# Ordering of reused scratch memory in the GNN kernel: table setup on VectorE, ScalarE's entry to the first round, and the SAGE running means

A Trainium2 kernel in raw Bass, reviewed for correctness before it was run.

## The reference

~~~python
import numpy as np
import jax
import jax.numpy as jnp
def _softmax(x, axis=-1):
    return jax.nn.softmax(x, axis=axis)
def _gelu(x):
    return jax.nn.gelu(x, approximate=True)
def _silu(x):
    return jax.nn.silu(x)
def _sigmoid(x):
    return jax.nn.sigmoid(x)
def _layernorm(x, axis=-1, eps=1e-05):
    m = jnp.mean(x, axis=axis, keepdims=True)
    v = jnp.var(x, axis=axis, keepdims=True)
    return (x - m) / jnp.sqrt(v + eps)
def _scatter_add(tgt, idx, src, axis=0):
    return tgt.at[idx].add(src)
def _segment_sum(src, seg, n):
    return jax.ops.segment_sum(src, seg, n)
kernel_name = 'mk_gnn_resnorm_d4_gnn_r64_5554bc'
def setup_inputs(seed: int=0):
    np.random.seed(seed)
    _w = jnp.asarray
    def _rec_inputs():
        import jax
        import jax.numpy as jnp
        _gk = jax.random.key(seed)
        x = -0.000202 + 1 * jax.random.normal(jax.random.fold_in(_gk, 1), (100000, 128), jnp.float32)
        src = jax.random.randint(jax.random.fold_in(_gk, 2), (50000,), 0, 100000, jnp.int32)
        dst = jnp.minimum((100000 * jax.random.uniform(jax.random.fold_in(_gk, 3), (50000,)) ** 2.0).astype(jnp.int32), 99999)
        _o = jnp.argsort(dst, stable=True)
        src = src[_o]
        dst = dst[_o]
        edge_attr_10 = 0.000254407 + 0.99978 * jax.random.normal(jax.random.fold_in(_gk, 12), (50000, 10), jnp.float32)
        edge_weight = jax.random.uniform(jax.random.fold_in(_gk, 14), (50000,), jnp.float32, 0.0, 1)
        return (x, src, dst, edge_attr_10, edge_weight)
    x, src, dst, edge_attr_10, edge_weight = _rec_inputs()
    def _L0_gnn_setup():
        import jax, jax.numpy as jnp
        import numpy as np
        N_NODES = 50000
        N_EDGES = 12500
        D = 128
        H = 128
        def _sage_conv(x, src, dst, W_l, b_l, W_r, n_nodes):
            agg = jax.ops.segment_sum(x[src], dst, num_segments=n_nodes)
            cnt = jax.ops.segment_sum(jnp.ones((src.shape[0],), x.dtype), dst, num_segments=n_nodes)
            mean = agg / jnp.maximum(cnt, 1.0)[:, None]
            out = mean @ W_l + b_l + x @ W_r
            norm = jnp.linalg.norm(out, axis=-1, keepdims=True)
            return out / jnp.maximum(norm, 1e-12)
        key = jax.random.key(seed)
        ks = jax.random.split(key, 8)
        s = 1.0 / np.sqrt(D)
        return {'x': jax.random.normal(ks[0], (N_NODES, D), dtype=jnp.float32), 'edge_index': jax.random.randint(ks[1], (2, N_EDGES), 0, N_NODES, dtype=jnp.int64), 'W1_l': jax.random.normal(ks[2], (D, H), dtype=jnp.float32) * s, 'b1_l': jax.random.normal(ks[3], (H,), dtype=jnp.float32) * s, 'W1_r': jax.random.normal(ks[4], (D, H), dtype=jnp.float32) * s, 'W2_l': jax.random.normal(ks[5], (H, H), dtype=jnp.float32) * s, 'b2_l': jax.random.normal(ks[6], (H,), dtype=jnp.float32) * s, 'W2_r': jax.random.normal(ks[7], (H, H), dtype=jnp.float32) * s}
    _L0_gnn_all = _L0_gnn_setup()
    _L0_gnn_in = {k: v for k, v in _L0_gnn_all.items() if k in ('W1_l', 'b1_l', 'W1_r', 'W2_l', 'b2_l', 'W2_r')}
    del _L0_gnn_all
    def _L1_gnn_setup():
        import jax, jax.numpy as jnp
        import numpy as np
        N_NODES = 50000
        N_EDGES = 9375
        DIM = 128
        N_LAYERS = 4
        key = jax.random.key(seed)
        k_x, k_e, k_wl, k_wr = jax.random.split(key, 4)
        scale = 1.0 / np.sqrt(DIM)
        x = jax.random.normal(k_x, (N_NODES, DIM), dtype=jnp.float32)
        edge_index = jax.random.randint(k_e, (2, N_EDGES), 0, N_NODES, dtype=jnp.int64)
        Wl = jax.random.normal(k_wl, (N_LAYERS, DIM, DIM), dtype=jnp.float32) * scale
        Wr = jax.random.normal(k_wr, (N_LAYERS, DIM, DIM), dtype=jnp.float32) * scale
        b = jnp.zeros((N_LAYERS, DIM), dtype=jnp.float32)
        return {'x': x, 'Wl': Wl, 'Wr': Wr, 'b': b, 'edge_index': edge_index}
    _L1_gnn_all = _L1_gnn_setup()
    _L1_gnn_in = {k: v for k, v in _L1_gnn_all.items() if k in ('Wl', 'Wr', 'b')}
    del _L1_gnn_all
    def _L2_gnn_setup():
        import jax, jax.numpy as jnp
        import numpy as np
        N = 100000
        E = 25000
        DIN = 128
        DOUT = 128
        H = 4
        DS = DOUT // H
        key = jax.random.key(seed)
        ks = jax.random.split(key, 8)
        x = jax.random.normal(ks[0], (N, DIN), dtype=jnp.float32)
        rows = jax.random.randint(ks[1], (E,), 0, N, dtype=jnp.int32)
        cols = jax.random.randint(ks[2], (E,), 0, N, dtype=jnp.int32)
        vals = jnp.ones((E,), dtype=jnp.float32)
        W0 = jax.random.normal(ks[3], (DOUT, DIN), dtype=jnp.float32) * 0.05
        b0 = jax.random.normal(ks[4], (DOUT,), dtype=jnp.float32) * 0.05
        W1 = jax.random.normal(ks[5], (DOUT, DIN), dtype=jnp.float32) * 0.05
        b1 = jax.random.normal(ks[6], (DOUT,), dtype=jnp.float32) * 0.05
        att = jax.random.normal(ks[7], (H, DS), dtype=jnp.float32) * 0.05
        scale = jnp.ones((DOUT,), dtype=jnp.float32)
        offset = jnp.zeros((DOUT,), dtype=jnp.float32)
        return {'x': x, 'rows': rows, 'cols': cols, 'vals': vals, 'W0': W0, 'b0': b0, 'W1': W1, 'b1': b1, 'att': att, 'scale': scale, 'offset': offset}
    _L2_gnn_all = _L2_gnn_setup()
    _L2_gnn_in = {k: v for k, v in _L2_gnn_all.items() if k in ('W0', 'b0', 'W1', 'b1', 'att', 'scale', 'offset')}
    del _L2_gnn_all
    def _L3_gnn_setup():
        import jax, jax.numpy as jnp
        import numpy as np
        N_NODES = 50000
        N_EDGES = 12500
        IN_DIM = 128
        HID = 128
        EDGE_DIM = 10
        BN_EPS = 1e-05
        key = jax.random.key(seed)
        ks = jax.random.split(key, 12)
        s = 0.05
        return {'x': jax.random.normal(ks[0], (N_NODES, IN_DIM), dtype=jnp.float32), 'edge_index': jax.random.randint(ks[1], (2, N_EDGES), 0, N_NODES, dtype=jnp.int32), 'edge_attr': jax.random.normal(ks[2], (N_EDGES, EDGE_DIM), dtype=jnp.float32), 'Wq': jax.random.normal(ks[3], (HID, IN_DIM), dtype=jnp.float32) * s, 'bq': jnp.zeros((HID,), dtype=jnp.float32), 'Wk': jax.random.normal(ks[4], (HID, IN_DIM), dtype=jnp.float32) * s, 'bk': jnp.zeros((HID,), dtype=jnp.float32), 'Wv': jax.random.normal(ks[5], (HID, IN_DIM), dtype=jnp.float32) * s, 'bv': jnp.zeros((HID,), dtype=jnp.float32), 'We': jax.random.normal(ks[6], (HID, EDGE_DIM), dtype=jnp.float32) * s, 'Wskip': jax.random.normal(ks[7], (HID, IN_DIM), dtype=jnp.float32) * s, 'bskip': jnp.zeros((HID,), dtype=jnp.float32), 'gamma': jnp.ones((HID,), dtype=jnp.float32), 'beta': jnp.zeros((HID,), dtype=jnp.float32)}
    _L3_gnn_all = _L3_gnn_setup()
    _L3_gnn_in = {k: v for k, v in _L3_gnn_all.items() if k in ('Wq', 'bq', 'Wk', 'bk', 'Wv', 'bv', 'We', 'Wskip', 'bskip', 'gamma', 'beta')}
    del _L3_gnn_all
    return {'x': x, 'src': src, 'dst': dst, 'edge_attr_10': edge_attr_10, 'edge_weight': edge_weight, 'L0_gnn_W1_l': _L0_gnn_in['W1_l'], 'L0_gnn_b1_l': _L0_gnn_in['b1_l'], 'L0_gnn_W1_r': _L0_gnn_in['W1_r'], 'L0_gnn_W2_l': _L0_gnn_in['W2_l'], 'L0_gnn_b2_l': _L0_gnn_in['b2_l'], 'L0_gnn_W2_r': _L0_gnn_in['W2_r'], 'L1_gnn_Wl': _L1_gnn_in['Wl'], 'L1_gnn_Wr': _L1_gnn_in['Wr'], 'L1_gnn_b': _L1_gnn_in['b'], 'L2_gnn_W0': _L2_gnn_in['W0'], 'L2_gnn_b0': _L2_gnn_in['b0'], 'L2_gnn_W1': _L2_gnn_in['W1'], 'L2_gnn_b1': _L2_gnn_in['b1'], 'L2_gnn_att': _L2_gnn_in['att'], 'L2_gnn_scale': _L2_gnn_in['scale'], 'L2_gnn_offset': _L2_gnn_in['offset'], 'L3_gnn_Wq': _L3_gnn_in['Wq'], 'L3_gnn_bq': _L3_gnn_in['bq'], 'L3_gnn_Wk': _L3_gnn_in['Wk'], 'L3_gnn_bk': _L3_gnn_in['bk'], 'L3_gnn_Wv': _L3_gnn_in['Wv'], 'L3_gnn_bv': _L3_gnn_in['bv'], 'L3_gnn_We': _L3_gnn_in['We'], 'L3_gnn_Wskip': _L3_gnn_in['Wskip'], 'L3_gnn_bskip': _L3_gnn_in['bskip'], 'L3_gnn_gamma': _L3_gnn_in['gamma'], 'L3_gnn_beta': _L3_gnn_in['beta']}
def reference(x, src, dst, edge_attr_10, edge_weight, L0_gnn_W1_l, L0_gnn_b1_l, L0_gnn_W1_r, L0_gnn_W2_l, L0_gnn_b2_l, L0_gnn_W2_r, L1_gnn_Wl, L1_gnn_Wr, L1_gnn_b, L2_gnn_W0, L2_gnn_b0, L2_gnn_W1, L2_gnn_b1, L2_gnn_att, L2_gnn_scale, L2_gnn_offset, L3_gnn_Wq, L3_gnn_bq, L3_gnn_Wk, L3_gnn_bk, L3_gnn_Wv, L3_gnn_bv, L3_gnn_We, L3_gnn_Wskip, L3_gnn_bskip, L3_gnn_gamma, L3_gnn_beta):
    import jax
    import jax.numpy as jnp
    def _L0_gnn_ref(x, edge_index, W1_l, b1_l, W1_r, W2_l, b2_l, W2_r):
        import jax, jax.numpy as jnp
        import numpy as np
        N_NODES = 50000
        N_EDGES = 12500
        D = 128
        H = 128
        def _sage_conv(x, src, dst, W_l, b_l, W_r, n_nodes):
            agg = jax.ops.segment_sum(x[src], dst, num_segments=n_nodes)
            cnt = jax.ops.segment_sum(jnp.ones((src.shape[0],), x.dtype), dst, num_segments=n_nodes)
            mean = agg / jnp.maximum(cnt, 1.0)[:, None]
            out = mean @ W_l + b_l + x @ W_r
            norm = jnp.linalg.norm(out, axis=-1, keepdims=True)
            return out / jnp.maximum(norm, 1e-12)
        src, dst = (edge_index[0], edge_index[1])
        n = x.shape[0]
        h = jax.nn.relu(_sage_conv(x, src, dst, W1_l, b1_l, W1_r, n))
        h = jax.nn.relu(_sage_conv(h, src, dst, W2_l, b2_l, W2_r, n))
        return h
    def _L1_gnn_ref(x, Wl, Wr, b, edge_index):
        import jax, jax.numpy as jnp
        import numpy as np
        N_NODES = 50000
        N_EDGES = 9375
        DIM = 128
        N_LAYERS = 4
        src, dst = (edge_index[0], edge_index[1])
        n = x.shape[0]
        ones = jnp.ones((src.shape[0],), dtype=x.dtype)
        deg = jax.ops.segment_sum(ones, dst, num_segments=n)
        inv_deg = 1.0 / jnp.maximum(deg, 1.0)
        def sage_conv(h, W_l, W_r, bias):
            agg = jax.ops.segment_sum(h[src], dst, num_segments=n) * inv_deg[:, None]
            return jax.nn.relu(agg @ W_l + h @ W_r + bias)
        h = x
        for i in range(Wl.shape[0]):
            h = sage_conv(h, Wl[i], Wr[i], b[i])
        return h
    def _L2_gnn_ref(x, rows, cols, vals, W0, b0, W1, b1, att, scale, offset):
        import jax, jax.numpy as jnp
        import numpy as np
        N = 100000
        E = 25000
        DIN = 128
        DOUT = 128
        H = 4
        DS = DOUT // H
        n = x.shape[0]
        feat_src = (x @ W0.T + b0).reshape(n, H, DS)
        el = jax.nn.leaky_relu(jnp.einsum('nhd,hd->nh', feat_src, att), 0.2)
        el_e = el[cols]
        mx = jax.ops.segment_max(el_e, rows, num_segments=n)
        ev = jnp.exp(el_e - mx[rows]) * vals[:, None]
        denom = jnp.clip(jax.ops.segment_sum(ev, rows, num_segments=n), 1e-10)
        num = jax.ops.segment_sum(ev[:, :, None] * feat_src[cols], rows, num_segments=n)
        feat_aggr = (num / denom[:, :, None]).reshape(n, H * DS)
        feat_self = x @ W1.T + b1
        h = jax.nn.relu(feat_aggr + feat_self)
        mean = h.mean(axis=1, keepdims=True)
        var = h.var(axis=1, keepdims=True)
        return (h - mean) * jax.lax.rsqrt(var + 1e-09) * scale[None, :] + offset[None, :]
    def _L3_gnn_ref(x, edge_index, edge_attr, Wq, bq, Wk, bk, Wv, bv, We, Wskip, bskip, gamma, beta):
        import jax, jax.numpy as jnp
        import numpy as np
        N_NODES = 50000
        N_EDGES = 12500
        IN_DIM = 128
        HID = 128
        EDGE_DIM = 10
        BN_EPS = 1e-05
        N = x.shape[0]
        d = Wq.shape[0]
        src, dst = (edge_index[0], edge_index[1])
        q_all = x @ Wq.T + bq
        k_all = x @ Wk.T + bk
        v_all = x @ Wv.T + bv
        e = edge_attr @ We.T
        q = q_all[dst]
        k = k_all[src] + e
        v = v_all[src] + e
        scale = 1.0 / jnp.sqrt(jnp.asarray(d, dtype=x.dtype))
        alpha = (q * k).sum(-1) * scale
        amax = jax.ops.segment_max(alpha, dst, num_segments=N)
        ex = jnp.exp(alpha - amax[dst])
        denom = jax.ops.segment_sum(ex, dst, num_segments=N)
        w = ex / denom[dst]
        agg = jax.ops.segment_sum(v * w[:, None], dst, num_segments=N)
        out = agg + x @ Wskip.T + bskip
        h = jax.nn.relu(out)
        mean = h.mean(0)
        var = ((h - mean) ** 2).mean(0)
        return gamma * (h - mean) * jax.lax.rsqrt(var + BN_EPS) + beta
    edge_index = jnp.stack([src, dst])
    x = _layernorm(x + _L0_gnn_ref(x, edge_index, L0_gnn_W1_l, L0_gnn_b1_l, L0_gnn_W1_r, L0_gnn_W2_l, L0_gnn_b2_l, L0_gnn_W2_r), axis=-1)
    x = _layernorm(x + _L1_gnn_ref(x, L1_gnn_Wl, L1_gnn_Wr, L1_gnn_b, edge_index), axis=-1)
    x = _layernorm(x + _L2_gnn_ref(x, src, dst, edge_weight, L2_gnn_W0, L2_gnn_b0, L2_gnn_W1, L2_gnn_b1, L2_gnn_att, L2_gnn_scale, L2_gnn_offset), axis=-1)
    x = _layernorm(x + _L3_gnn_ref(x, edge_index, edge_attr_10, L3_gnn_Wq, L3_gnn_bq, L3_gnn_Wk, L3_gnn_bk, L3_gnn_Wv, L3_gnn_bv, L3_gnn_We, L3_gnn_Wskip, L3_gnn_bskip, L3_gnn_gamma, L3_gnn_beta), axis=-1)
    return x
_drawn_inputs = setup_inputs
def setup_inputs(seed=0):
    import zlib
    import numpy as np
    out = dict(_drawn_inputs(seed))
    spreads = {'L1_gnn_b': (0.0, 0.1),
     'L2_gnn_scale': (1.0, 0.2),
     'L2_gnn_offset': (0.0, 0.1),
     'L3_gnn_bq': (0.0, 0.8),
     'L3_gnn_bk': (0.0, 0.8),
     'L3_gnn_bv': (0.0, 0.1),
     'L3_gnn_bskip': (0.0, 0.1),
     'L3_gnn_gamma': (1.0, 0.2),
     'L3_gnn_beta': (0.0, 0.1)}
    factors = {'L0_gnn_W1_l': 3.781, 'L0_gnn_b1_l': 8.0, 'L2_gnn_att': 4.931}
    for name, (base, spread) in spreads.items():
        noise = np.random.default_rng([zlib.crc32(name.encode()), seed]).standard_normal(out[name].shape)
        drawn = base * np.exp(spread * noise) if base else spread * noise
        out[name] = jnp.asarray(drawn.astype(out[name].dtype))
    for name, factor in factors.items():
        out[name] = (out[name] * factor).astype(out[name].dtype)
    return out
~~~

## The kernel before

This version failed with a data race:

~~~text
RaceCondition: Single-core race (core 0)
WRITE(nat_Wk) without proper synchronization with prior op READ(nat_Wk) which is PE instruction #4, but this WRITE is only synchronized with PE instructions through #0.
Prior Instruction I-7251 :  PE Matmult out=[dt.float32@edge_bank1_set+128:[[512, 128], [1, 128]]] in=[dt.float32@ident_set:[[128, 128], [1, 128]], dt.float32@nat_Wk_set:[[128, 128], [1, 128]]] start_tensor_calc=True stop_tensor_calc=True is_transpose=True tile_size=(128, 128) tile_position=(0, 0)  update:S[prep_pe]++1
Current Instruction I-14625 : DVE TensorTensor out=[dt.float32@nat_Wk_set:[[128, 98], [1, 98]]] in=[dt.bfloat16@rest_ones_set:[[128, 98], [1, 98]], dt.float32@ident_set:[[128, 98], [1, 98]]] op=AluOpType.subtract 
~~~

Parts that the change does not touch are left out, as marked.

~~~python
from contextlib import ExitStack
import concourse.bass as bass
from concourse import mybir
F32 = mybir.dt.float32
I32 = mybir.dt.int32
U8 = mybir.dt.uint8
BF16 = mybir.dt.bfloat16
F16 = mybir.dt.float16
ALU = mybir.AluOpType
ACT = mybir.ActivationFunctionType
AX_X = mybir.AxisListType.X
P = 128
RPP = 4
GROUP = P * RPP
UNIT = 2 * GROUP
CPB = 4
BLOCK = P * CPB
BIG = 1e30
LN_EPS = 1e-5
LOW_BITS = 9
DIGITS = 1 << LOW_BITS
REC = 4
# ... lines 23 to 32 left out
def gnn_kernel(nc, io, out):
    N = io["x"].shape[0]
    E = io["src"].shape[0]
    D = io["x"].shape[1]
    EDIM = io["edge_attr_10"].shape[1]
    HEADS, HDIM = io["L2_gnn_att"].shape
    assert D == P and HEADS * HDIM == D
    Stage.every = []
    UNITS = N // UNIT
    TAILP = (N - UNITS * UNIT - GROUP) // RPP
    assert UNITS * UNIT + GROUP + TAILP * RPP == N and 0 < TAILP <= P
    BLOCKS = -(-E // BLOCK)
    BLOCKS += BLOCKS % 2
    PAIRS = BLOCKS // 2
    EPAD = BLOCKS * BLOCK
    FULLB = E // BLOCK
    RESTE = E - FULLB * BLOCK
    assert FULLB == BLOCKS - 1 and 1 < RESTE < BLOCK
    NOWHERE = 1 << 17
    assert N <= NOWHERE and NOWHERE >> LOW_BITS < DIGITS
    NODES = (UNITS + 1) * UNIT
    LASTN = N - UNITS * UNIT - GROUP
    WINDOWS = NODES // P
    assert EPAD > E and P < LASTN < 2 * P
    assert NODES <= NOWHERE and DIGITS < WINDOWS <= 2 * DIGITS
    WIDTHS = [DIGITS, (NOWHERE >> LOW_BITS) + 8]
    SHIFT = UNIT.bit_length() - 1
    SAGE, GAT, TR = "sage", "gat", "tr"
    SLOTS = 128
    assert UNITS + 1 < SLOTS
    roomy = {n: nc.dram_tensor(n, [SLOTS * UNIT, D], F32).ap() for n in ("node_a", "node_b", "node_x")}
    dram = {n: roomy[n][0:NODES] for n in roomy}
    dram.update({n: nc.dram_tensor(n, [NODES, D], F32).ap() for n in ("agg0", "agg1", "x_rows")})
    x_in, node_a, node_b, node_x = dram["x_rows"], dram["node_a"], dram["node_b"], dram["node_x"]
    rank_rows = nc.dram_tensor("rank_rows", [P + EPAD + BLOCK, D], F32).ap()
# ... lines 68 to 73 left out
    ROUNDS = [
# ... lines 75 to 83 left out
    NR = len(ROUNDS)
    STAGGERED = (GAT, TR,)
    R_GAT, R_TR, R_OUT = 6, 7, 8
# ... lines 87 to 97 left out
    BEHIND = ("norm_ln", "relu_ln")
    behind_rounds = sorted(r for k in BEHIND for r in tails[k])
    with ExitStack() as ctx:
        def sb(name, shape, dt=F32):
            return ctx.enter_context(nc.sbuf_tensor(name, shape, dt))
        def sb2(name, shape, dt=F32):
            return [sb(f"{name}{k}", shape, dt) for k in range(2)]
        def sem(name):
            return ctx.enter_context(nc.semaphore(name))
# ... lines 107 to 112 left out
        keep_dram = [nc.dram_tensor(f"keep_dram{t}", [EPAD], U8).ap() for t in range(2)]
        weight_dram = nc.dram_tensor("weight_dram", [EPAD], F32).ap()
        rec_dram = [nc.dram_tensor(f"rec_dram{t}", [EPAD, REC], F32).ap() for t in range(2)]
        attr_dram = nc.dram_tensor("attr_dram", [EPAD, EDIM], F32).ap()
# ... lines 117 to 244 left out
        pe_bank = [ctx.enter_context(nc.psum_tensor(f"edge_bank{k}", [P, BLOCK], F32)) for k in range(4)]
        ht_bank = [ctx.enter_context(nc.psum_tensor(f"ht_bank{k}", [P, GROUP], F32)) for k in range(2)]
        o_bank = [ctx.enter_context(nc.psum_tensor(f"o_bank{k}", [P, GROUP], F32)) for k in range(2)]
# ... lines 248 to 268 left out
        TOTALS, BACKWARD, ROWS, RANKS, TAKEN, PRESENT = range(1, 7)
# ... lines 270 to 411 left out
        PREP_W = [("W0", pe_bank[0], 0), ("W1", pe_bank[0], P), ("Wq", pe_bank[1], 0), ("Wk", pe_bank[1], P),
# ... lines 413 to 415 left out
        ZERO_DMAS = 2 * len(big_zero)
        ctx.enter_context(nc.allow_non_contiguous_dma(reason="vectors as columns and every 1024th destination, once"))
        block = ctx.enter_context(nc.Block())
        FILLS = 10
        LOADS = []
        keep_loads = soft_rounds
        GROUPS = 2 * UNITS + 1
        COPIED = 15
        assert GROUPS % COPIED == 0
        X_COPIES = GROUPS // COPIED * RPP + 5
        @block.sync
        def _(sp):
# ... lines 428 to 479 left out
            for r in range(NR):
# ... lines 481 to 487 left out
                if r == R_GAT:
                    sp.wait_ge(zeroed, ZERO_DMAS * 16)
                if r in keep_loads:
                    sp.dma_start(keep[:], row(keep_dram[order(r)]).to_broadcast([P, EPAD])).then_inc(keep_in, 16)
# ... lines 492 to 570 left out
        def _(pool):
            pool.memset(ident[:], 0.0).then_inc(prep_pool, 1)
            pool.memset(before_ones[:], 0.0).then_inc(prep_pool, 1)
            pool.memset(rest_ones[:], 1.0).then_inc(prep_pool, 1)
            pool.iota(place_i[:], pattern=[[1, BLOCK]], base=(BLOCKS - 1) * BLOCK, channel_multiplier=-BLOCK).then_inc(prep_pool, 1)
            pool.iota(most_units[:], pattern=[[2, PAIRS]], base=0, channel_multiplier=0).then_inc(prep_pool, 1)
# ... lines 577 to 583 left out
            pool.affine_select(out=before_ones[:], in_=before_ones[:], compare_op=ALU.is_ge, fill=1.0, base=0,
                               pattern=[[-1, P]], channel_multiplier=1).then_inc(prep_pool, 1)
            pool.affine_select(out=rest_ones[:], in_=rest_ones[:], compare_op=ALU.is_ge, fill=0.0, base=0,
                               pattern=[[-1, P]], channel_multiplier=1).then_inc(prep_pool, 1)
            for n in range(2):
# ... lines 589 to 597 left out
            PAUSES = 4 * PAIRS - 2
            GATHER_PAUSES = 2 * (PAIRS - 1)
# ... lines 600 to 603 left out
            for r in range(NR):
# ... lines 605 to 607 left out
                if r == R_GAT:
                    pool.wait_ge(zeroed, ZERO_DMAS * 16)
                if r > 0:
                    for s in range(2):
# ... lines 612 to 660 left out
        def _(pe):
            pe.wait_ge(prep_pool, 11)
            pe.wait_ge(loaded, 16 * len(LOADS))
            for name, bank, col in PREP_W:
                pe.transpose(bank[:, col:col + P], natural[name][:], ident[:]).then_inc(prep_pe, 1)
            pe.transpose(pe_bank[3][0:EDIM, 0:P], we_nat[:], ident[:]).then_inc(prep_pe, 1)
            pe.wait_ge(att_ready, 1)
            pe.matmul(o_bank[0][:, 0:P], natural["W0"][:], att_rep[:], start=True, stop=True)
            pe.matmul(o_bank[0][:, P:P + 1], att_rep[:], cols[:, C_B0:C_B0 + 1], start=True, stop=True,
                      skip_group_check=True).then_inc(prep_pe, 1)
            pe.wait_ge(prep_act, 9)
            def transposed(tables, semaphore):
                for t, bank in tables:
                    for k in range(CPB):
                        last = pe.transpose(bank[:, k * BLOCKS:(k + 1) * BLOCKS], t[:, k * P:(k + 1) * P],
                                            ident[0:BLOCKS, 0:BLOCKS])
                last.then_inc(semaphore, 1)
            pe.wait_ge(last_start, 1)
            pe.transpose(pe_bank[0][0:1, 0:BLOCKS], carry_col[:], ident[0:BLOCKS, 0:BLOCKS]).then_inc(last_start_t, 1)
            pe.wait_ge(first_start, 1)
            pe.transpose(pe_bank[1][0:BLOCKS, 0:1], carry_row[:, 1:BLOCKS + 1], ident[0:1, 0:1]).then_inc(first_start_t, 1)
            for t in range(2):
                pe.wait_ge(tab_ready, t + 1)
                pe.transpose(pe_bank[1][0:1, 0:BLOCKS], key_f[:, 0:1], ident[0:BLOCKS, 0:BLOCKS])
                transposed([(otherc_f, ht_bank[0]), (keyc_f, ht_bank[1]), (scat_f, o_bank[1])], tab_t)
                if t == 1:
                    break
                pe.wait_ge(rank_step, TOTALS)
                pe.matmul(pe_bank[2][0:BLOCKS, 0:1], later_ones, rank_f[:, BLOCK - 1:BLOCK], start=True, stop=True).then_inc(rank_turn, 1)
                pe.wait_ge(rank_step, BACKWARD)
                pe.transpose(pe_bank[0][0:2, 0:BLOCKS], back_col[:], ident[0:BLOCKS, 0:BLOCKS])
                pe.transpose(pe_bank[0][0:2, BLOCKS:2 * BLOCKS], stay_col[:], ident[0:BLOCKS, 0:BLOCKS]).then_inc(rank_turn, 1)
                pe.wait_ge(rank_step, ROWS)
                pe.transpose(pe_bank[2][0:BLOCKS, 0:2], back_row[:, 0:BLOCKS], ident[0:2, 0:2]).then_inc(rank_turn, 1)
                pe.wait_ge(rank_step, RANKS)
                pe.wait_ge(tab_used, 1)
                for k in range(CPB):
                    pe.transpose(pe_bank[3][0:1, (1 + k) * BLOCKS:(2 + k) * BLOCKS], starts_f[:, 2 + k:3 + k], ident[0:BLOCKS, 0:BLOCKS])
                for c in range(2):
                    pe.transpose(o_bank[0][0:1, c * BLOCKS:(c + 1) * BLOCKS], starts_f[:, c:c + 1], ident[0:BLOCKS, 0:BLOCKS])
                pe.matmul(pe_bank[3][:, 0:BLOCKS], keep_f[:, 0:1].to_broadcast([BLOCKS, P]), ident[0:BLOCKS, 0:BLOCKS],
                          start=True, stop=True, skip_group_check=True)
                transposed([(local_f, ht_bank[0]), (degree_f, ht_bank[1]), (slot_f, o_bank[1]), (window_f, pe_bank[0]),
                            (node_f, pe_bank[2])], rank_turn)
                pe.wait_ge(rank_step, TAKEN)
                for n in range(2):
# ... lines 707 to 724 left out
                    pe.wait_ge(totals_copied, n + 1)
                    pe.matmul(rank[1][:, 0:width_n], ident[:], picked[:, 0:width_n], start=True, stop=False, skip_group_check=True)
                    def earlier(k):
                        pe.matmul(rank[k % 2][:, 0:width_n], before_ones[:], onehot[k][:, 0:width_n], start=False, stop=False,
                                  skip_group_check=True).then_inc(ranked, 1)
                    def the_rest(k, more):
                        pe.matmul(rank[k % 2][:, 0:width_n], rest_ones[:], onehot[k][:, 0:width_n], start=False, stop=False,
                                  skip_group_check=True).then_inc(counted[k], 1)
                        if more:
# ... lines 734 to 768 left out
            for r in range(NR):
                kind, tail = ROUNDS[r][0:2]
                def sage_turn(i, q, r=r):
                    _, starts = nc.values_load_multi_w_load_instructions(
                        tile_starts[0:1, bass.ds(block_of(i, q, r) * CPB, CPB)], engines=[mybir.EngineType.PE],
                        min_val=0, max_val=BLOCK - P)
                    pe.wait_ge(run_ready[q], run_ready.at(r, i))
                    pe.matmul(pe_bank[q][:], no_ones[:], no_ones[:].unsqueeze(1).to_broadcast([P, CPB, P]), start=True, stop=False,
                              skip_group_check=True)
# ... lines 778 to 783 left out
                def sage_pair(i, r=r):
                    for q in range(2):
                        pe.wait_ge(run_ready[q], run_ready.at(r, i + 1))
                        pe.wait_ge(y_ready[q], y_ready.at(r, i))
                        for k in range(CPB):
# ... lines 789 to 794 left out
                def rows_out(i, q, r):
                    pe.wait_ge(sums_ready[q], sums_ready.at(r, i + 1))
                    for k in range(CPB):
                        pe.transpose(pe_bank[q][:, k * P:(k + 1) * P], num[q][:, k * P:(k + 1) * P], ident[:])
                    for k in range(CPB):
                        if r == R_TR:
                            last = pe.transpose(pe_bank[2 + q][:, k:k + 1], den[q][0:1, k * P:(k + 1) * P], ident[0:1, 0:1])
                        else:
                            last = pe.matmul(pe_bank[2 + q][:, k * HEADS:(k + 1) * HEADS], den[q][:, k * P:(k + 1) * P],
                                             head_pick[:], start=True, stop=True, skip_group_check=True)
                    last.then_inc(yp_ready[q], 1)
                def gat_front(i, q, r=r):
                    pe.wait_ge(gathered[q], gathered.at(r, i + 1))
                    pe.wait_ge(y_ready[q], y_ready.at(r, i))
                    for k in range(CPB):
                        last = pe.transpose(pe_bank[q][:, k * P:(k + 1) * P], gath[q][:, k, :], ident[:])
                    last.then_inc(gt_ready[q], 1)
                    pe.wait_ge(gts_ready[q], gts_ready.at(r, i + 1))
                    pe.matmul(pe_bank[q][:], w_att[:], gsrc_t[q][:], start=True, stop=True).then_inc(lin_ready[q], 1)
                    pe.matmul(pe_bank[2 + q][:], w0_t[:], gsrc_t[q][:], start=True, stop=True).then_inc(val_ready[q], 1)
                def tr_front(i, q, r=r):
# ... lines 816 to 818 left out
                    for k in range(CPB):
                        pe.transpose(pe_bank[q][:, k * P:(k + 1) * P], gath[q][:, k, :], ident[:])
                    for k in range(CPB):
                        last = pe.transpose(pe_bank[2 + q][:, k * P:(k + 1) * P], gath_d[q][:, k, :], ident[:])
                    last.then_inc(gt_ready[q], 1)
                    pe.wait_ge(extra_in[q], extra_in.at(r, i + 1))
# ... lines 825 to 856 left out
                def front(u, r=r, tail=tail):
                    for s in range(2):
# ... lines 859 to 863 left out
                        for j in range(RPP):
                            last = pe.transpose(ht_bank[s][:, j * P:j * P + p], h_in[s][0:p, j, :], ident[0:p, 0:p])
                        last.then_inc(htp_ready[s], 1)
                    for s in range(2):
# ... lines 868 to 876 left out
                def turned(u, s, r=r):
                    pe.wait_ge(h_loaded[s], h_loaded.at(r, u + 1))
                    pe.wait_ge(ht_ready[s], ht_ready.at(r, u))
                    for j in range(RPP):
                        last = pe.transpose(ht_bank[s][:, j * P:(j + 1) * P], h_in[s][:, j, :], ident[:])
                    last.then_inc(htp_ready[s], 1)
                def own_rows(u, s, r=r, tail=tail):
# ... lines 884 to 906 left out
                def unit(u, r=r, tail=tail):
                    if not isinstance(u, int) or u + 1 <= UNITS:
                        front(u + 1)
                    if tail == "tr":
                        for s in range(2):
# ... lines 912 to 915 left out
                            for j in range(RPP):
                                last = pe.transpose(ht_bank[s][:, j * P:j * P + p], h_out[s][0:p, j, :], ident[0:p, 0:p])
                            last.then_inc(hot_ready[s], 1)
                if kind == GAT:
# ... lines 920 to 937 left out
            def out_front(u):
                for s in range(2):
# ... lines 940 to 942 left out
                    for j in range(RPP):
                        last = pe.transpose(ht_bank[s][:, j * P:j * P + p], h_in[s][0:p, j, :], ident[0:p, 0:p])
                    last.then_inc(htp_ready[s], 1)
                for s in range(2):
# ... lines 947 to 949 left out
                    for j in range(RPP):
                        last = pe.transpose(o_bank[s][0:p, j * P:(j + 1) * P], h_t[s][:, j, 0:p], ident[:])
                    last.then_inc(mm_ready[s], 1)
            pe.wait_ge(bn_coef, 1)
# ... lines 954 to 956 left out
        def _(act):
# ... lines 958 to 970 left out
            for to, bank, col in ([(w0_t, pe_bank[0], 0), (w_r[R_GAT], pe_bank[0], P), (wq_t, pe_bank[1], 0),
                                                 (wk_t, pe_bank[1], P), (wv_t, pe_bank[2], 0), (w_r[R_TR], pe_bank[2], P)]):
                act.wait_ge(prep_pe, 7)
                act.activation(to[:], bank[:, col:col + P], ACT.Copy).then_inc(prep_act, 1)
            act.activation(we_t[:], pe_bank[3][0:EDIM, 0:P], ACT.Copy).then_inc(prep_act, 1)
            act.wait_ge(prep_pe, 8)
            act.activation(w_att[:], o_bank[0][:, 0:P], ACT.Copy).then_inc(prep_act, 1)
            act.activation(cols[:, C_BATT:C_BATT + 1], o_bank[0][:, P:P + 1], ACT.Copy).then_inc(prep_act, 1)
            act.wait_ge(ends_in, 32)
            for t, first, p, j in [(t, *z) for t in range(2) for z in big_zero]:
                act.dma_start(agg[t][first:first + p * j].rearrange("(p j) f -> p (j f)", j=j),
                              zeros[0:p, 0:j * P]).then_inc(zeroed, 16)
            act.wait_ge(tables_done, 1)
            for r in range(NR):
# ... lines 985 to 1118 left out
                        roots(u, r)
                        for s in range(2):
                            normalised(u, s, r)
                    for s in range(2):
                        store(u, s, r, h_to)
                def finish(e, s, r=r, h_to=h_to, h_to_roomy=h_to_roomy):
                    p = width(e - 1, s) if isinstance(e, int) else P
                    act.wait_ge(rs_ready[0], rs_ready.at(r, e + 1))
                    act.wait_ge(stored[s], stored.at(r, e))
                    for j in range(RPP):
                        last = act.activation(h_out[s][0:p, j, :], t2_at(s, p, e + 1, j), ACT.Identity,
                                              scale=small2[0:p, 2, s * RPP + j:s * RPP + j + 1],
                                              bias=small2[0:p, 3, s * RPP + j:s * RPP + j + 1])
                    last.then_inc(out_ready[s], 1)
                    act.wait_ge(out_ready[s], out_ready.at(r, e + 1))
                    to = group_dram(h_to, e - 1, s, r) if isinstance(e, int) else slot_dram(h_to_roomy, e, s)
                    act.dma_start(to, flat(h_out[s], p)).then_inc(stored[s], 16)
                def roots(u, r):
                    act.wait_ge(var_ready[0], var_ready.at(r, u + 1))
                    act.activation(small[:, 4, :], small[:, 3, :], ACT.Sqrt, scale=1.0 / P, bias=eps_cols[:, 0:1]).then_inc(sd_ready[0], 1)
                def normalised(u, s, r, of=t2, turn=0):
                    p = width(u, s)
                    act.wait_ge(rs_ready[0], rs_ready.at(r, u + 1))
                    act.wait_ge(stored[s], stored.at(r, u))
                    for j in range(RPP - 1 if r == R_OUT else RPP):
                        last = act.activation(h_out[s][0:p, j, :], of[s][0:p, j, :], ACT.Identity,
                                              scale=small2[0:p, 2 + 2 * turn, s * RPP + j:s * RPP + j + 1],
                                              bias=small2[0:p, 3 + 2 * turn, s * RPP + j:s * RPP + j + 1])
                    last.then_inc(out_ready[s], 1)
                def fetch(function, before):
                    act.wait_ge(fetched, before + 1)
                    act.activation(spark[:, 1:2], spark[:, 0:1], function).then_inc(fetched, 1)
                if r == 0:
                    fetch(ACT.Sqrt, 0)
                if kind == TR:
                    fetch(ACT.Exp, 2 * PAIRS + 1)
                    tr_front(0, 0)
                if kind == GAT:
                    for q in range(2):
                        gat_front(0, q)
                    exponentials(0, 0, r)
                front(0)
                schedule(act, r, {SAGE: sage_pair, GAT: gat_pair, TR: tr_pair}[kind], lambda i: None,
                         relu_unit if tail == "relu" else unit)
                if tail in BEHIND:
                    roots(UNITS + 1, r)
                    for s in range(2):
                        finish(UNITS + 1, s)
            act.wait_ge(bn_var, 1)
            act.activation(bn_work[:, 3:4], bn_work[:, 2:3], ACT.Sqrt).then_inc(prep_act, 1)
            r = R_OUT
            act.wait_ge(bn_coef, 1)
            def out_front(u):
                for s in range(2):
                    p = width(u, s)
                    act.wait_ge(htp_ready[s], htp_ready.at(r, u + 1))
                    act.wait_ge(mm_ready[s], mm_ready.at(r, u))
                    act.activation(h_t[s][:, :, 0:p], ht_bank[s][:].rearrange("p (j n) -> p j n", j=RPP)[:, :, 0:p],
                                   ACT.Identity, scale=bn_work[:, 4:5], bias=bn_work[:, 5:6]).then_inc(ht_ready[s], 1)
            def finished(u, turn):
                for s in range(2):
                    normalised(u, s, r, (t2, total)[turn], turn)
                for s in range(2):
                    act.wait_ge(part_ready[s], u + 1)
                    act.wait_ge(out_ready[s], out_ready.at(r, u + 1))
                    if isinstance(u, int) and u == UNITS and s == 1:
                        first = u * UNIT + GROUP
# ... lines 1186 to 1201 left out
        def _(dve):
            NW = NOWHERE
# ... lines 1204 to 1222 left out
            dve.memset(back_row[:, 0:1], 0.0)
            dve.memset(idx[0][:, 0:2, :], 0)
            dve.memset(idx[1][:, BLOCKS:BLOCKS + 2, :], 0)
            for t in range(2):
                dve.memset(before_f[t][:], float(NW + 1))
                dve.memset(after_f[t][:], float(NW))
            dve.memset(all_ones[:], 1.0)
            dve.memset(no_ones[:], 0.0)
            dve.memset(spark[:], 0.0)
            dve.memset(eps_cols[:, 0:1], LN_EPS)
            dve.memset(eps_cols[:, 1:2], 1e-9)
            for t in (*t2_both, small, small2, mv):
                dve.memset(t[:], 1.0)
            dve.memset(carry[0][:], 0.0)
            dve.memset(carry[1][:], 0.0)
            dve.memset(rec_t[:], 0.0)
            done(dve.memset(carry_row[:], 0.0))
            dve.wait_ge(loaded, 16 * len(LOADS))
            done(dve.tensor_scalar(att_rep[:], head_mask[:], cols[:, C_ATT:C_ATT + 1], None, ALU.mult))
            dve.sem_inc(att_ready, 1)
            dve.wait_ge(prep_pool, 11)
            for part in range(3):
                done(dve.tensor_copy(b_low[:], b_rep[:]))
                done(dve.tensor_copy(b_wide[:], b_low[:]))
                if part == 0:
                    done(dve.tensor_scalar(b_parts[:], b_wide[:], ident[0:3, 0:1], None, ALU.mult))
                else:
                    done(dve.scalar_tensor_tensor(b_parts[:], b_wide[:], ident[0:3, part:part + 1], b_parts[:], ALU.mult, ALU.add))
                done(dve.tensor_tensor(b_rep[:], b_rep[:], b_wide[:], ALU.subtract))
            dve.tensor_copy(iota_f[:], iota_i[:])
            dve.tensor_copy(window_no[:, 0:DIGITS], iota_i[:])
            dve.tensor_scalar(window_no[:, DIGITS:WINDOWS], iota_i[:, 0:WINDOWS - DIGITS], float(DIGITS), None, ALU.add)
            dve.tensor_scalar(node_no[:], iota_i[:, 0:P], 1.0, None, ALU.add)
            dve.tensor_tensor(later_ones, rest_ones[0:BLOCKS, 0:BLOCKS], ident[0:BLOCKS, 0:BLOCKS], ALU.subtract)
            dve.tensor_copy(pos_f[:], place_i[:])
            dve.tensor_copy(key_f[:], dst_i[:, ::-1])
            dve.tensor_copy(wt_f[:], scat_f[:, ::-1])
            done(dve.tensor_copy(other_f[:], src_i[:, ::-1]))
            def row_numbers(to, of):
                done(dve.tensor_copy(bits[0], of))
                dve.tensor_scalar(bits[1], bits[0], P - 1, 2, ALU.bitwise_and, ALU.logical_shift_left)
                done(dve.tensor_scalar(bits[2], bits[0], 7, RPP - 1, ALU.logical_shift_right, ALU.bitwise_and))
                done(dve.tensor_scalar(bits[0], bits[0], LOW_BITS, LOW_BITS, ALU.logical_shift_right, ALU.logical_shift_left))
                done(dve.tensor_tensor(bits[1], bits[1], bits[2], ALU.bitwise_or))
                done(dve.tensor_tensor(bits[0], bits[0], bits[1], ALU.bitwise_or))
                done(dve.tensor_copy(to, bits[0]))
            def build_ranks():
                done(dve.tensor_copy(bits[0], key_f[:]))
                dve.tensor_scalar(bits[1], bits[0], 7, None, ALU.logical_shift_right)
                dve.tensor_scalar(bits[2], bits[0], P - 1, None, ALU.bitwise_and)
                done(dve.tensor_copy(after_i[:], after_f[0][:]))
                dve.tensor_copy(window_f, bits[1])
                dve.tensor_scalar(node_f, bits[2], 1.0, None, ALU.add)
                dve.tensor_scalar(first_f, keep_f[:], -1.0, 1.0, ALU.mult, ALU.add)
                done(dve.tensor_scalar(after_i[:], after_i[:], 7, None, ALU.logical_shift_right))
                dve.tensor_tensor(last_win_f[:, 0:BLOCK - 1], window_f[:, 0:BLOCK - 1], window_f[:, 1:BLOCK], ALU.not_equal)
                done(dve.tensor_copy(after_w[:], after_i[:]))
                dve.tensor_tensor(last_win_f[:, BLOCK - 1:BLOCK], window_f[:, BLOCK - 1:BLOCK], after_w[:], ALU.not_equal)
                done(dve.tensor_tensor_scan(rank_f, zeros[0:BLOCKS, 0:BLOCK], first_f, 0.0, ALU.add, ALU.add))
                dve.sem_inc(rank_step, 1)
                dve.wait_ge(rank_turn, TOTALS)
                done(dve.tensor_copy(block_base[:], pe_bank[2][0:BLOCKS, 0:1]))
                done(dve.tensor_scalar(rank_f, rank_f, block_base[:], -1.0, ALU.add, ALU.add))
                spread = ((inv_f[:], last_run_f, degree_f), (rank_f, last_win_f, final_f))
                for c, (value, ends_here, _) in enumerate(spread):
                    dve.tensor_scalar(stay_f[c], ends_here, -1.0, 1.0, ALU.mult, ALU.add)
                    dve.tensor_reduce(stay_col[:, c:c + 1], ends_here, AX_X, ALU.max)
                    done(dve.tensor_tensor(value_f[c], value, ends_here, ALU.mult))
                for c, (_, _, to) in enumerate(spread):
                    done(dve.tensor_tensor_scan(to[:, ::-1], stay_f[c][:, ::-1], value_f[c][:, ::-1], 0.0, ALU.mult, ALU.add))
                    dve.tensor_copy(back_col[:, c:c + 1], to[:, 0:1])
                done(dve.tensor_scalar(stay_col[:], stay_col[:], -1.0, 1.0, ALU.mult, ALU.add))
                dve.sem_inc(rank_step, 1)
                dve.wait_ge(rank_turn, BACKWARD)
                done(dve.tensor_copy(stay_row[:], pe_bank[0][0:2, BLOCKS:2 * BLOCKS]))
                done(dve.tensor_tensor_scan(back_row[:, 1:BLOCKS + 1], stay_row[:], pe_bank[0][0:2, 0:BLOCKS],
                                            0.0, ALU.mult, ALU.add))
                dve.sem_inc(rank_step, 1)
                dve.wait_ge(rank_turn, ROWS)
                done(dve.tensor_copy(back_col[:], pe_bank[2][0:BLOCKS, 0:2]))
                for c, (_, _, to) in enumerate(spread):
                    done(dve.tensor_tensor_scan(to[:, ::-1], stay_f[c][:, ::-1], value_f[c][:, ::-1], back_col[:, c:c + 1],
                                                ALU.mult, ALU.add))
                done(dve.reciprocal(degree_f, degree_f))
                done(dve.tensor_tensor(slot_f, rank_f, final_f, ALU.subtract))
                done(dve.scalar_tensor_tensor(slot_f, slot_f, float(P), first_f, ALU.add, ALU.mult))
                dve.tensor_scalar(slot_f, slot_f, -1.0, None, ALU.add)
                done(dve.tensor_scalar(local_f, rank_f, rank_f[:, 0:1], None, ALU.subtract))
                dve.tensor_scalar(starts_f[:, 0:1], rank_f[:, 0:1], float(P), None, ALU.add)
                dve.tensor_copy(starts_f[:, 1:2], local_f[:, BLOCK - 1:BLOCK])
                done(dve.tensor_copy(starts_f[:, 2:2 + CPB], local_f.rearrange("b (k e) -> b k e", k=CPB)[:, :, 0]))
                by_tile = local_f.rearrange("b (k e) -> b k e", k=CPB)
                done(dve.tensor_tensor(by_tile, by_tile, starts_f[:, 2:2 + CPB].unsqueeze(2).to_broadcast([BLOCKS, CPB, P]), ALU.subtract))
                done(dve.tensor_scalar(local_f, local_f, 1.0, None, ALU.add))
                dve.sem_inc(rank_step, 1)
# ... lines 1318 to 1348 left out
            def build_tables(t):
# ... lines 1350 to 1366 left out
                if t == 0:
                    done(dve.tensor_tensor(start_f[:], keep_f[:], pos_f[:], ALU.mult))
                    done(dve.tensor_tensor(start_f[:], pos_f[:], start_f[:], ALU.subtract))
                    done(dve.tensor_reduce(carry_col[:], start_f[:], AX_X, ALU.max))
                    dve.sem_inc(last_start, 1)
# ... lines 1372 to 1377 left out
                    done(dve.tensor_tensor_scan(inv_f[:], start_f[:], start_f[:], carry_col[:], ALU.max, ALU.max))
                    done(dve.tensor_tensor(inv_f[:], pos_f[:], inv_f[:], ALU.subtract))
                    done(dve.tensor_scalar(inv_f[:], inv_f[:], 1.0, None, ALU.add))
                dve.sem_inc(tab_ready, 1)
# ... lines 1382 to 1478 left out
            for r in range(NR):
                kind, tail = ROUNDS[r][0:2]
                eper = {SAGE: 0, GAT: 2 * 8, TR: 2 * 6}[kind]
                uper = {"norm": 2, "norm_ln": 5, "relu": 0, "relu_ln": 3, "gat": 4 + 4 + 4, "tr": 0}[tail]
                if r in keep_loads:
                    dve.wait_ge(keep_in, 16 * len([x for x in keep_loads if x <= r]))
                for q in range(2):
                    dve.wait_ge(gathered[q], gathered.at(r, 0))
                    dve.tensor_copy(g_idx[q][:], idx[order(r)][:, table_block(0, q, r), 0:2 * CPB]).then_inc(gidx_ready[q], 1)
                def next_gather(i, q, r):
                    dve.wait_ge(gathered[q], gathered.at(r, i + 1))
                    if ROUNDS[r][0] == TR:
                        dve.wait_ge(gathered_d[q], gathered_d.at(r, i + 1))
                    dve.tensor_copy(g_idx[q][:], idx[order(r)][:, bass.ds(table_block(i + 1, q, r), 1), 0:2 * CPB].rearrange("p o k -> p (o k)")
                                    ).then_inc(gidx_ready[q], 1)
                def next_scatter(i, q, r):
                    dve.wait_ge(scattered[q], scattered.at(r, i))
                    dve.tensor_copy(s_idx[q][:], idx[order(r)][:, bass.ds(table_block(i, q, r), 1), 2 * CPB:3 * CPB].rearrange("p o k -> p (o k)")
                                    ).then_inc(sidx_ready[q], 1)
                def keep_of(i, q, r=r):
                    return keep[:, bass.ds(block_of(i, q, r) * BLOCK, BLOCK)]
                def rank_hot(i, q, r=r):
                    dve.wait_ge(gt_ready[q], gt_ready.at(r, i))
                    b = table_block(i, q, r)
                    for k in range(CPB):
                        last = dve.tensor_scalar(hot_rank[q][:, k, :], node_no[:], local[:, bass.ds(b, 1), k], inv[:, bass.ds(b, 1), k],
                                                 ALU.is_equal, ALU.mult)
                    last.then_inc(rank_hot_ready[q], 1)
                def means(i, q, r=r):
                    b = block_of(i, q, r)
                    at = dve.value_load(last_ranks[0:1, bass.ds(b, 1)], min_val=0, max_val=BLOCK - 1)
                    dve.wait_ge(gt_ready[q], gt_ready.at(r, i + 1))
                    dve.wait_ge(yp_ready[q], yp_ready.at(r, i))
                    dve.tensor_copy(mean_t[q][:, 1:BLOCK], pe_bank[q][:, 1:BLOCK])
                    dve.wait_ge(run_ready[1 - q], run_ready.at(r, i + q))
                    dve.scalar_tensor_tensor(mean_t[q][:, 0:1], mean_t[1 - q][:, bass.ds(at, 1)], goes_on[:, bass.ds(b, 1)],
                                             pe_bank[q][:, 0:1], ALU.mult, ALU.add).then_inc(run_ready[q], 1)
                def node_hot(u, r=r):
                    for s in range(2):
                        dve.wait_ge(mm_ready[s], mm_ready.at(r, u))
                        of = node_of[:, bass.ds(first_window(u, s), RPP)]
                        dve.tensor_tensor(hot_node[s], node_no[:].unsqueeze(1).to_broadcast([P, RPP, P]),
                                          of.unsqueeze(2).to_broadcast([P, RPP, P]), ALU.is_equal).then_inc(node_hot_ready[s], 1)
                def sage_first(r=r):
                    for q in range(2):
                        next_gather(0, q, r)
                    for q in range(2):
                        rank_hot(0, q)
                    node_hot(0)
                    for q in range(2):
                        means(0, q)
                    for q in range(2):
                        rank_hot(1, q)
                def sage_pair(i, r=r):
                    if isinstance(i, int) and i == PAIRS - 1:
                        return
                    for q in range(2):
                        next_gather(i + 1, q, r)
                        means(i + 1, q)
                    for q in range(2):
                        rank_hot(i + 2, q)
                def maxima(i, q, r, st, logits):
                    before = 1 - q
                    dve.wait_ge(neg_ready[q], neg_ready.at(r, i + 1))
                    st.wait()
                    st.done(dve.tensor_tensor_scan(seg_max[q][:], start_neg[q][:, 0:BLOCK], logits,
                                                   seg_max[before][:, BLOCK - 1:BLOCK], ALU.add, ALU.max))
                    st.done(dve.tensor_tensor_scan(full_max[q][:, ::-1], start_neg[q][:, BLOCK:0:-1], seg_max[q][:, ::-1], -BIG,
                                                   ALU.add, ALU.max))
                    st.mark(dve.tensor_scalar(carry[q][:, 0:1], seg_max[before][:, BLOCK - 1:BLOCK], full_max[q][:, 0:1], 0.0,
                                              ALU.subtract, ALU.min))
                    dve.tensor_tensor(expd[q][:], logits, full_max[q][:], ALU.subtract).then_inc(shift_ready[q], 1)
                def sums(i, q, r, st, values, bias_col, weighted_by):
                    before = 1 - q
# ... lines 1553 to 1635 left out
                def statistics(st, u, of, ready):
# ... lines 1637 to 1643 left out
                    dve.sem_inc(dve_turn, 1)
                    st.mark(dve.tensor_tensor(mv[:, 1, :], st6[:, :, 1], st6[:, :, 4], ALU.subtract))
                    dve.tensor_tensor(mv[:, 2, :], st6[:, :, 2], st6[:, :, 5], ALU.add)
                    dve.tensor_tensor(mv[:, 0, :], st6[:, :, 1], st6[:, :, 4], ALU.add)
# ... lines 1648 to 1788 left out
            done(dve.tensor_tensor(bn_work[:, 7:8], bn_work[:, 0:1], bn_work[:, 4:5], ALU.mult))
            done(dve.tensor_tensor(bn_work[:, 5:6], cols[:, C_BETA:C_BETA + 1], bn_work[:, 7:8], ALU.subtract))
            dve.sem_inc(bn_coef, 1)
            r = R_OUT
# ... lines 1793 to 1831 left out
_INS = ["x", "src", "dst", "edge_attr_10", "edge_weight", "L0_gnn_W1_l", "L0_gnn_b1_l", "L0_gnn_W1_r", "L0_gnn_W2_l",
# ... lines 1833 to 1835 left out
def kernel(**inputs):
# ... lines 1837 to 1841 left out
    for name in _INS:
        a = _np.ascontiguousarray(inputs[name])
        arrays[f"in_{name}_dram"] = a
        io[name] = nc.dram_tensor(f"in_{name}_dram", a.shape, mybir.dt.from_np(a.dtype), kind="ExternalInput").ap()
    out = nc.dram_tensor("out_0_dram", inputs["x"].shape, F32, kind="ExternalOutput").ap()
# ... lines 1847 to 1850 left out
~~~

## The change

The change orders several reuses of memory against their earlier readers. The triangular matrix `later_ones`, which shares storage with `nat_Wk`, is now built at the head of `build_ranks`, after TensorE has finished its weight preparation. ScalarE waits for its zero-fill DMAs before it starts round 0. In the SAGE mean step, the wait on the other buffer's step now precedes the copy into the current buffer.

~~~diff
--- before.py
+++ after.py
@@ -1148,8 +1148,9 @@
                 def fetch(function, before):
                     act.wait_ge(fetched, before + 1)
                     act.activation(spark[:, 1:2], spark[:, 0:1], function).then_inc(fetched, 1)
                 if r == 0:
+                    act.wait_ge(zeroed, ZERO_DMAS * 16)
                     fetch(ACT.Sqrt, 0)
                 if kind == TR:
                     fetch(ACT.Exp, 2 * PAIRS + 1)
                     tr_front(0, 0)
@@ -1252,9 +1253,8 @@
             dve.tensor_copy(iota_f[:], iota_i[:])
             dve.tensor_copy(window_no[:, 0:DIGITS], iota_i[:])
             dve.tensor_scalar(window_no[:, DIGITS:WINDOWS], iota_i[:, 0:WINDOWS - DIGITS], float(DIGITS), None, ALU.add)
             dve.tensor_scalar(node_no[:], iota_i[:, 0:P], 1.0, None, ALU.add)
-            dve.tensor_tensor(later_ones, rest_ones[0:BLOCKS, 0:BLOCKS], ident[0:BLOCKS, 0:BLOCKS], ALU.subtract)
             dve.tensor_copy(pos_f[:], place_i[:])
             dve.tensor_copy(key_f[:], dst_i[:, ::-1])
             dve.tensor_copy(wt_f[:], scat_f[:, ::-1])
             done(dve.tensor_copy(other_f[:], src_i[:, ::-1]))
@@ -1266,8 +1266,10 @@
                 done(dve.tensor_tensor(bits[1], bits[1], bits[2], ALU.bitwise_or))
                 done(dve.tensor_tensor(bits[0], bits[0], bits[1], ALU.bitwise_or))
                 done(dve.tensor_copy(to, bits[0]))
             def build_ranks():
+                dve.wait_ge(prep_pe, 8)
+                dve.tensor_tensor(later_ones, rest_ones[0:BLOCKS, 0:BLOCKS], ident[0:BLOCKS, 0:BLOCKS], ALU.subtract)
                 done(dve.tensor_copy(bits[0], key_f[:]))
                 dve.tensor_scalar(bits[1], bits[0], 7, None, ALU.logical_shift_right)
                 dve.tensor_scalar(bits[2], bits[0], P - 1, None, ALU.bitwise_and)
                 done(dve.tensor_copy(after_i[:], after_f[0][:]))
@@ -1508,10 +1510,10 @@
                     b = block_of(i, q, r)
                     at = dve.value_load(last_ranks[0:1, bass.ds(b, 1)], min_val=0, max_val=BLOCK - 1)
                     dve.wait_ge(gt_ready[q], gt_ready.at(r, i + 1))
                     dve.wait_ge(yp_ready[q], yp_ready.at(r, i))
+                    dve.wait_ge(run_ready[1 - q], run_ready.at(r, i + q))
                     dve.tensor_copy(mean_t[q][:, 1:BLOCK], pe_bank[q][:, 1:BLOCK])
-                    dve.wait_ge(run_ready[1 - q], run_ready.at(r, i + q))
                     dve.scalar_tensor_tensor(mean_t[q][:, 0:1], mean_t[1 - q][:, bass.ds(at, 1)], goes_on[:, bass.ds(b, 1)],
                                              pe_bank[q][:, 0:1], ALU.mult, ALU.add).then_inc(run_ready[q], 1)
                 def node_hot(u, r=r):
                     for s in range(2):
~~~

## The check

The check is the build for the chip, then a run in the instruction-level simulator with its race detector on. The run must end, and the outputs must be finite and agree with the reference within bounds. The ways it can end:

A. it passes
B. a data race: two accesses to the same memory (SBUF, PSUM or DRAM) that nothing orders, a PSUM bank conflict among them
C. a semaphore race: a wait that different increments can meet, or an increment or clear that is not ordered with a wait and can change what the wait sees
D. deadlock or hang: instructions wait on each other for ever, whether the build finds the cycle, the simulator stops, or the run times out
E. NaN or inf turns up in an output or on the way
F. wrong values: finite, but they differ from the reference by more than the check allows
G. a read of memory that was never written or still holds another tile's data, or an access out of bounds
H. the build refuses the kernel: no space, an operand or instruction that the hardware rules do not allow, or a check of the builder such as low-precision accumulation
I. the chip stops the program with an error

## The review, before the run

**`later_ones` over `nat_Wk` (the reported race).** TensorE reads `nat_Wk` in the fourth preparation transpose. ScalarE copies out six square weights, so `PREP_W` gives six increments of `prep_pe`. The `we_nat` transpose gives the seventh, and the second of the `o_bank[0]` matmuls gives the eighth. Matmuls complete in program order, so `dve.wait_ge(prep_pe, 8)` covers the read of `nat_Wk`. It also covers the read of `natural["W0"]`.

Only TensorE increments `prep_pe` in the code shown, so no other increment can satisfy this wait early.

**Can that wait hang?** Before its eighth increment TensorE needs `prep_pool` 11, `loaded` and `att_ready` 1. VectorE gives `att_ready` long before `build_ranks`. TensorE's later wait on `rank_step` comes after the eighth increment. No cycle.

**`later_ones` towards its reader.** TensorE reads it after `pe.wait_ge(rank_step, TOTALS)`, where TOTALS is 1. VectorE's first `dve.sem_inc(rank_step, 1)` follows several `done(...)` calls that come after the new write, and VectorE is in order. The inputs `rest_ones` and `ident` were covered by `prep_pool` 11. Both operands start at partition 0 and the shape is still 98 by 98. The old position kept the matrix live across `build_tables(0)`. The new one shortens that life, so it adds no overlap with setup scratch.

**`zeroed`.** ScalarE issues one DMA per entry of `[(t, *z) for t in range(2) for z in big_zero]`. That is 2·len(big_zero) DMAs, each adding 16, and `ZERO_DMAS` is the same count. Waiting for the full total avoids the partial-count trap of several DMAs on one semaphore, which the Trainium skill's DMA page describes. The DMAs are issued earlier on the same engine and depend on nothing later, so the wait ends. `sp` and `pool` wait for the same total at `R_GAT`.

The wait orders ScalarE's later writes after the reads of `zeros`, and writes by engines downstream of ScalarE's semaphores. It does not by itself order a `sp` load or a `pool` gather that reuses `zeros`. The allocation of `zeros` is not shown.

**`means`.** Trip (i, 1) writes `mean_t[1][:, 1:BLOCK]`, while trip (i, 0) read `mean_t[1]` at the dynamic column `at`. The wait for q = 1 is `run_ready[0]` at i + 1, which is exactly the completion of (i, 0). For q = 0 it is `run_ready[1]` at i, the completion of (i − 1, 1), which read `mean_t[0]`. The copy now follows both.

VectorE itself made these increments earlier and the copy makes none, so the move cannot deadlock. TensorE's reads of `mean_t[q]` stay guarded by `yp_ready`. The next write to `pe_bank[q]` waits for `run_ready[q]`, attached to the last VectorE reader of that bank.

**`rank_hot`.** It waits for `gt_ready` of the turn that last used `hot_rank[q]`. The call for i + 2 waits on a count already met by `means(i + 1, q)`. Safe.

**Numerics, shapes, build.** No operand, dtype, tile size or formula changes. PSUM flags are untouched and no allocation is added.

**Least trust.** The earlier run stopped in setup, so the rounds have not been shown clean under the detector. The code shares storage heavily (`later_ones`, probably `zeros`, and the `bits` and `*_f` scratch). A further unsynchronised reuse in an omitted part is the main danger, most of all another writer of whatever shares `zeros`. Two of the three edits repair places the report did not name, which suggests the reuses were reviewed more widely. None of the code shown leaves a pair unordered.

Chances: A 0.59, B 0.22, C 0.03, D 0.05, E 0.01, F 0.06, G 0.02, H 0.01, I 0.01.

Forecast: A.

## The result

The version passed the check. It also gave the right result on a Trainium2 chip.

## Why

**The reported pair.** The earlier run named a VectorE write of `nat_Wk` against TensorE instruction #4, a transpose that reads `nat_Wk`. VectorE was ordered with TensorE only through #0. The writer is the `later_ones` subtraction: its operands are 98 by 98, taken from `rest_ones` and `ident`, which matches the printed instruction. In the old place it followed `dve.wait_ge(prep_pool, 11)` and `dve.wait_ge(loaded, 16 * len(LOADS))`. Those cover GpSimd's constants and the loads, but no TensorE read.

The new place starts with `dve.wait_ge(prep_pe, 8)`. ScalarE copies out six square weights after waiting for 7, so the loop over `PREP_W` gives 6 and the `we_nat` transpose gives 7. The second matmul into `o_bank[0]` gives 8. The read of `nat_Wk` lies before the eighth increment, so the write now follows it. The earlier failure and this pass decide that an ordering was needed there and that this one is enough for that pair.

**The wait can be met.** TensorE needs `att_ready` before its eighth increment. In VectorE's order `dve.sem_inc(att_ready, 1)` comes before `build_ranks` is even defined. A `prep_pe` wait of 8 placed above that line would have hung: VectorE would wait for TensorE, and TensorE for `att_ready`. A count of 9 would also hang unless an omitted line increments `prep_pe`.

**The new matrix reaches its reader.** TensorE uses `later_ones` after `pe.wait_ge(rank_step, TOTALS)`. Between the write and the first `dve.sem_inc(rank_step, 1)` stand several `done(...)` calls, the last on the scan that writes `rank_f`. The write has no `done` of its own. Put directly before the `sem_inc`, with nothing waited for in between, it could be signalled before its data had landed. The body of `done` is not printed, but a completion wait is what its uses require.

**The running means.** VectorE's step (i, 0) reads `mean_t[1]` at the dynamic column `at`, and step (i, 1) overwrites `mean_t[1][:, 1:BLOCK]`. For q = 1 the wait is `run_ready[0]` at i + 1, which is the completion of (i, 0). For q = 0 it is `run_ready[1]` at i, the completion of (i − 1, 1), which read `mean_t[0]`. The old order let the copy go out before that wait. The waits meet increments that VectorE issued earlier, so the move cannot hang. The Trainium skill's page "VectorE: DVE Perf Modes" reports same-engine hazards on a chip when no semaphore stands between two instructions; its cases are reads after writes, whereas this one is a write after a read.

**The zero-fill.** ScalarE issues `2 * len(big_zero)` DMAs, each adding 16, and `act.wait_ge(zeroed, ZERO_DMAS * 16)` asks for exactly that sum. A smaller count could pass with some DMAs still reading `zeros`. The DMAs precede the wait on the same engine, so it ends.

**Not settled.** The earlier run stopped at the `nat_Wk` pair, so it says nothing about the other two edits. Whether this version would fail without either of them is not run. What shares storage with `zeros` is not visible, so the exact pair closed by the `zeroed` wait is unknown.

## On a chip

A simulator pass leaves open what state the chip brings to the kernel: the Trainium skill's PSUM page says the written-bits persist from the previous kernel, so an accumulation group must not rely on the bits it finds: a first matmul in its bank has to clear them, or the data has to be zeroed first. Here the run on the chip gave the right result, which answers the question for that run and not for every timing.

## The review in hindsight

The forecast was right. The step that decided it was the count for `dve.wait_ge(prep_pe, 8)`: six weight transposes, one for `we_nat`, one for the `o_bank[0]` matmuls, with the read of `nat_Wk` before the eighth and `att_ready` already given. The second sound step was working `means` out for both values of q and finding that each wait names the completion of the step that read the buffer about to be overwritten.

One argument was weak: "Two of the three edits repair places the report did not name, which suggests the reuses were reviewed more widely." That the diff touches more places does not show that the remaining reuses are ordered. The review rightly kept 0.22 on a further race, because the earlier run had stopped in setup and the storage behind `zeros` was not visible.

## What to carry to other kernels

When scratch takes over the storage of an input, list the last reader of the old contents on every engine and in every DMA, and check that the new writer waits for a count lying after that read. Then check that the count can be reached from where the wait stands: the engine that gives it must not need anything the waiter gives later. With two alternating buffers, a wait placed between two writes does not protect the first, so work out for each buffer which earlier step reads it. A race report names one pair, so other reuses must be checked separately.
